# Attention pipeline: row-0 router logits split into two halves over two steps, PV output banks reassigned, activation-table preloads and setup work moved between steps

A Trainium2 kernel in raw Bass, reviewed for correctness before it was run.

## The reference

~~~python
import numpy as np
import jax
import jax.numpy as jnp
def _softmax(x, axis=-1):
    return jax.nn.softmax(x, axis=axis)
def _gelu(x):
    return jax.nn.gelu(x, approximate=True)
def _silu(x):
    return jax.nn.silu(x)
def _sigmoid(x):
    return jax.nn.sigmoid(x)
def _layernorm(x, axis=-1, eps=1e-05):
    m = jnp.mean(x, axis=axis, keepdims=True)
    v = jnp.var(x, axis=axis, keepdims=True)
    return (x - m) / jnp.sqrt(v + eps)
def _scatter_add(tgt, idx, src, axis=0):
    return tgt.at[idx].add(src)
def _segment_sum(src, seg, n):
    return jax.ops.segment_sum(src, seg, n)
kernel_name = 'mk_adaln_d1_jaxref_r8_71baa8'
def setup_inputs(seed: int=0):
    np.random.seed(seed)
    _w = jnp.asarray
    def _L0_attn_setup():
        import jax, jax.numpy as jnp
        import numpy as np
        HIDDEN = 256
        KEY = 256
        EPS = 1e-05
        key = jax.random.key(seed)
        k1, k2, k3 = jax.random.split(key, 3)
        B, S = (4, 256)
        x = jax.random.normal(k1, (B, S, HIDDEN), dtype=jnp.float32)
        bq = 1.0 / np.sqrt(HIDDEN)
        qkv = jax.random.uniform(k2, (HIDDEN, KEY * 3), minval=-bq, maxval=bq, dtype=jnp.float32)
        bo = 1.0 / np.sqrt(KEY)
        o_proj = jax.random.uniform(k3, (KEY, HIDDEN), minval=-bo, maxval=bo, dtype=jnp.float32)
        gamma = jnp.ones((HIDDEN,), dtype=jnp.float32)
        beta = jnp.zeros((HIDDEN,), dtype=jnp.float32)
        return {'x': x, 'qkv': qkv, 'o_proj': o_proj, 'gamma': gamma, 'beta': beta}
    _L0_attn_in = _L0_attn_setup()
    def _L0_ffn_setup():
        import jax, jax.numpy as jnp
        import numpy as np
        TOP_K = 4
        key = jax.random.key(seed)
        ks = jax.random.split(key, 8)
        B, S, D, E, H, HS = (2, 256, 256, 16, 128, 512)
        scaled = lambda k, shape, fan: jax.random.normal(k, shape, jnp.float32) * fan ** (-0.5)
        return {'x': jax.random.normal(ks[0], (B, S, D), jnp.float32), 'w_router': scaled(ks[1], (D, E), D), 'we1': scaled(ks[2], (E, D, H), D), 'we3': scaled(ks[3], (E, D, H), D), 'we2': scaled(ks[4], (E, H, D), H), 'ws1': scaled(ks[5], (D, HS), D), 'ws3': scaled(ks[6], (D, HS), D), 'ws2': scaled(ks[7], (HS, D), HS)}
    _L0_ffn_in = _L0_ffn_setup()
    _L0_c = _w((lambda *s: np.random.randn(*s).astype(np.float32) * 0.05)(2, 256))
    _L0_wmod = _w((lambda *s: np.random.randn(*s).astype(np.float32) * 0.05)(256, 6 * 256) * 256 ** (-0.5))
    _d = {'L0_attn_x': _L0_attn_in['x'], 'L0_attn_qkv': _L0_attn_in['qkv'], 'L0_attn_o_proj': _L0_attn_in['o_proj'], 'L0_attn_gamma': _L0_attn_in['gamma'], 'L0_attn_beta': _L0_attn_in['beta'], 'L0_ffn_w_router': _L0_ffn_in['w_router'], 'L0_ffn_we1': _L0_ffn_in['we1'], 'L0_ffn_we3': _L0_ffn_in['we3'], 'L0_ffn_we2': _L0_ffn_in['we2'], 'L0_ffn_ws1': _L0_ffn_in['ws1'], 'L0_ffn_ws3': _L0_ffn_in['ws3'], 'L0_ffn_ws2': _L0_ffn_in['ws2'], 'L0_c': _L0_c, 'L0_wmod': _L0_wmod}
    _x0 = _d['L0_attn_x']
    _d['L0_attn_x'] = jax.random.normal(jax.random.fold_in(jax.random.key(seed), 1), (2, 1024, 256), dtype=_x0.dtype)
    del _x0
    return _d
def reference(L0_attn_x, L0_attn_qkv, L0_attn_o_proj, L0_attn_gamma, L0_attn_beta, L0_ffn_w_router, L0_ffn_we1, L0_ffn_we3, L0_ffn_we2, L0_ffn_ws1, L0_ffn_ws3, L0_ffn_ws2, L0_c, L0_wmod):
    def _L0_attn_ref(x, qkv, o_proj, gamma, beta):
        import jax, jax.numpy as jnp
        import numpy as np
        HIDDEN = 256
        KEY = 256
        EPS = 1e-05
        residual = x
        mu = jnp.mean(x, axis=-1, keepdims=True)
        var = jnp.mean((x - mu) ** 2, axis=-1, keepdims=True)
        x_norm = (x - mu) / jnp.sqrt(var + EPS) * gamma + beta
        q = x_norm @ qkv[:, :KEY]
        k = x_norm @ qkv[:, KEY:2 * KEY]
        v = x_norm @ qkv[:, 2 * KEY:]
        scale = 1.0 / jnp.sqrt(jnp.float32(KEY))
        scores = jnp.einsum('bsk,btk->bst', q, k) * scale
        S_len = x.shape[1]
        causal = jnp.tril(jnp.ones((S_len, S_len), dtype=bool))
        scores = jnp.where(causal[None], scores, -jnp.inf)
        attn = jax.nn.softmax(scores, axis=-1)
        out = attn @ v
        out = out @ o_proj
        return out + residual
    def _L0_ffn_ref(x, w_router, we1, we3, we2, ws1, ws3, ws2):
        import jax, jax.numpy as jnp
        import numpy as np
        TOP_K = 4
        B, S, D = x.shape
        T = B * S
        E = w_router.shape[1]
        xt = x.reshape(T, D)
        probs = jax.nn.softmax(xt @ w_router, axis=-1)
        top_w, top_i = jax.lax.top_k(probs, TOP_K)
        top_w = top_w / jnp.sum(top_w, axis=-1, keepdims=True)
        cw = jnp.zeros((T, E), xt.dtype).at[jnp.arange(T)[:, None], top_i].add(top_w)
        g = jax.nn.silu(jnp.einsum('td,edh->teh', xt, we1)) * jnp.einsum('td,edh->teh', xt, we3)
        g = g * cw[:, :, None]
        moe_out = jnp.einsum('teh,ehd->td', g, we2)
        shared = jax.nn.silu(xt @ ws1) * (xt @ ws3) @ ws2
        k = TOP_K
        out = shared / (k + 1) + moe_out * (k / (k + 1))
        return out.reshape(B, S, D)
    x = L0_attn_x
    mod = (_silu(L0_c) @ L0_wmod).reshape(L0_c.shape[0], 6, 1, -1)
    sa, ca, ga, sb, cb, gb = (mod[:, 0], mod[:, 1], mod[:, 2], mod[:, 3], mod[:, 4], mod[:, 5])
    ga = (2 * (ga >= 0) - 1) * jnp.maximum(jnp.abs(ga), 0.25)
    gb = (2 * (gb >= 0) - 1) * jnp.maximum(jnp.abs(gb), 0.25)
    h = _layernorm(x, axis=-1) * (1 + ca) + sa
    x = x + ga * _L0_attn_ref(h, L0_attn_qkv, L0_attn_o_proj, L0_attn_gamma, L0_attn_beta)
    h = _layernorm(x, axis=-1) * (1 + cb) + sb
    x = x + gb * _L0_ffn_ref(h, L0_ffn_w_router, L0_ffn_we1, L0_ffn_we3, L0_ffn_we2, L0_ffn_ws1, L0_ffn_ws3, L0_ffn_ws2)
    return x
_drawn_inputs = setup_inputs
def setup_inputs(seed=0):
    import zlib
    import numpy as np
    out = dict(_drawn_inputs(seed))
    spreads = {'L0_attn_gamma': (1.0, 0.6), 'L0_attn_beta': (0.0, 0.8)}
    factors = {'L0_attn_qkv': 5.127,
     'L0_attn_o_proj': 5.288,
     'L0_ffn_w_router': 3.585,
     'L0_ffn_we1': 3.366,
     'L0_ffn_we3': 3.273,
     'L0_ffn_we2': 3.227,
     'L0_ffn_ws1': 7.321,
     'L0_ffn_ws3': 6.899,
     'L0_ffn_ws2': 6.845}
    for name, (base, spread) in spreads.items():
        noise = np.random.default_rng([zlib.crc32(name.encode()), seed]).standard_normal(out[name].shape)
        drawn = base * np.exp(spread * noise) if base else spread * noise
        out[name] = jnp.asarray(drawn.astype(out[name].dtype))
    for name, factor in factors.items():
        out[name] = (out[name] * factor).astype(out[name].dtype)
    return out
~~~

## The kernel before

This version passed the check below.

Parts that the change does not touch are left out, as marked.

~~~python
from contextlib import ExitStack
import concourse.bass as bass
from concourse import mybir
F32 = mybir.dt.float32
F32R = mybir.dt.float32r
ALU = mybir.AluOpType
ACT = mybir.ActivationFunctionType
AX = mybir.AxisListType
P = 128
D = 256
DC = D // P
B, S = 2, 1024
T = B * S
NT = S // P
TILES = B * NT
E = 16
TOPK = 4
H = 128
HS = 512
SH = HS // H
EX = SH + E
TB = 512
NB = T // TB
BT = TB // P
EPS = 1e-5
BANK = 512
MASKED = -1e30
GATE_FLOOR = 0.25
W1, W3, W2, WX = 0, D, 2 * D, 3 * D
UN = 4
NG = EX // UN
PEELED = 3
FIRST = -5
LAST = TILES
KEY_SLOTS = NT + 2
SPLIT_MM = 3
EARLY, MID = 11, 16
# ... lines 38 to 51 left out
UNITS = BT + 2 * (NT - BT)
PT_RING = 3
ROUTE = NT + 3
# ... lines 55 to 57 left out
R_SHIFTED = NT + 1
R_ROW = R_SHIFTED + 15
def adaln_block(nc, x, qkv, o_proj, gamma, beta, w_router, we1, we3, we2, ws1, ws3, ws2, c_in, wmod, out):
    cw_dram = nc.dram_tensor("cw_rows", (EX, T), F32, kind="Internal").ap()
    ctx = ExitStack()
    with ctx:
        def sb(name, shape, dt=F32):
            return ctx.enter_context(nc.sbuf_tensor(name, shape, dt))
        def sem(name):
            return ctx.enter_context(nc.semaphore(name))
# ... lines 68 to 72 left out
        mod_cols = sb("mod_cols", [P, B, 2, DC])
        gate_b = sb("gate_b", [P, NB, D])
        ident = sb("ident", [P, P])
        ident_r = sb("ident_r", [P, P], F32R)
        mask_r = sb("mask_r", [P, P], F32R)
        wr_hi = sb("wr_hi", [P, DC, P], F32R)
        wr_lo = sb("wr_lo", [P, DC, P], F32R)
        logits = sb("logits", [P, TILES, E])
        cols = sb("cols", [P, 4, DC])
        silu_c = sb("silu_c", [P, B, DC])
        minus_half = sb("minus_half", [P, 1])
        eps = sb("eps", [P, 1])
        bn = sb("bn", [P, 3, 4, 6])
        mv = sb("mv", [P, 3, 4, 2])
        veps = sb("veps", [P, 3, 4])
        rstd = sb("rstd", [P, 3, 4])
        shift = sb("shift", [P, 3, 4])
        negmax = sb("negmax", [P, 4])
        rowsum = sb("rowsum", [P, 4])
        rinv = sb("rinv", [P, 4])
        rpool = sb("rpool", [P, 17408], F32R)
        def r_part(at, n):
            return rpool[:, at:at + n]
        KS = KEY_SLOTS * P
        V_HI, Q_HI, V_LO, Q_LO = 0, KEY_SLOTS * D, KEY_SLOTS * D + 2 * D, 2 * KEY_SLOTS * D + 2 * D
# ... lines 98 to 116 left out
        G_HI, G_LO = V_HI + (NT - 2) * D, V_LO + (NT - 2) * D
# ... lines 118 to 149 left out
        nth_tie = rt[:, 320:448].rearrange("p (t e) -> p t e", e=E)
        cw = rt[:, 448:576].rearrange("p (t e) -> p t e", e=E)
        reset = rt[:, 576:704].rearrange("p (t e) -> p t e", e=E)
        need = rt[:, 704:712].rearrange("p (t e) -> p t e", e=1)
        total = rt[:, 712:720].rearrange("p (t e) -> p t e", e=1)
        ps = ctx.enter_context(nc.psum_tensor("ps", [P, 8, BANK], F32))
        X0, Y0, Y1, TR = 4, 6, 7, 6
        def score_banks(t):
            return ps[:, 2 * (t % 2):2 * (t % 2) + 2, :].rearrange("p b n -> p (b n)")[:, 0:(t % NT + 1) * P]
        def pv_bank(t):
            return 2 * (t % 2) + 1 if t < TILES - 1 else Y1
        s_ld_c, s_ld_cols, s_ld_qkv, s_ld_o, s_ld_wr = (sem(n) for n in (
            "ld_c", "ld_cols", "ld_qkv", "ld_o", "ld_wr"))
        s_ld_wmod = [sem(f"ld_wmod{n}") for n in range(3)]
        s_ld_w = sem("ld_w_early")
        s_ld_w2 = sem("ld_w_last")
        s_ld_w3 = sem("ld_w_middle")
        s_x = [sem(f"x_loaded{n}") for n in range(4)]
        s_cwb = [sem(f"weights_bcast{n}") for n in range(2)]
        s_shared = sem("shared_rows_stored")
        s_cwst = sem("cw_rows_stored")
        s_out = sem("out_stored")
        s_const, s_ones, s_siluc, s_silub, s_gt, s_wt_mm, s_wt_a, s_wt_d = (sem(n) for n in (
            "const", "ones", "siluc", "silub", "gate_chain", "wT_mm", "wT_act", "wT_dve"))
        s_mod1_mm, s_ga_mm, s_cols_mm, s_gb_mm = (sem(n) for n in ("mod1_mm", "gate_a_mm", "mod_cols_mm", "gate_b_mm"))
        s_mod1, s_ga_raw, s_ga, s_cols, s_gb_raw = (sem(n) for n in (
            "mod1", "gate_a_raw", "gate_a", "mod_cols", "gate_b_raw"))
        s_gb = sem("gate_b")
        s_wr0 = sem("router_pad_zeroed")
        s_constr, s_wqk_mm, s_wvo_mm, s_wvo_raw, s_wvf = (sem(n) for n in (
            "const_r", "wqk_mm", "wvo_mm", "wvo_raw", "wvo_gated"))
        s_wqk_hi, s_wqk_lo, s_wvo_hi, s_wvo_lo, s_wr_hi, s_wr_lo = (sem(n) for n in (
            "wqk_hi", "wqk_lo", "wvo_hi", "wvo_lo", "router_w_hi", "router_w_lo"))
        tl = {n: sem("t_" + n) for n in (
            "bn1", "stat1", "u", "h", "bn2", "stat2", "xlo", "negmax", "vqlo", "ptlo", "rinv", "x1", "bn3", "stat3",
            "hlo",
            "eps1", "rstd1", "eps2", "rstd2", "shift2", "rmul", "resid", "eps3", "rstd3", "shift3", "z2",
            "xT", "vq", "scores", "pT", "h2T", "pv",
            "xn", "xf", "xhi", "exp", "vqhi", "pthi", "h2f", "hhi")}
# ... lines 189 to 210 left out
        def _(sp):
# ... lines 212 to 247 left out
            def weights(b, e, k, n):
# ... lines 249 to 251 left out
                cut = row[:, b * TB:(b + 1) * TB] if isinstance(b, int) else row[:, bass.ds(b * TB, TB)]
                sp.dma_start(cwb[:, k % 2, :], cut.broadcast_to((P, TB))).then_inc(s_cwb[k % 2], 16)
            def store(b):
                sp.wait_ge(s_final, b + 1)
# ... lines 256 to 292 left out
            for half in range(2):
                sp.wait_ge(s_final_half[half], 1)
                rows = slice(half * BT // 2, (half + 1) * BT // 2)
                sp.dma_start(out_t[NB - 1, :, rows, :], y_out[:, rows, :]).then_inc(s_out, 16)
            sp.wait_ge(s_out, 16 * (NB + 1))
        @block.gpsimd
        def _(pool):
            nc.gpsimd.memset(ident[:], 1.0).then_inc(s_const, 1)
            nc.gpsimd.memset(mask_raw, 0.0).then_inc(s_const, 1)
            nc.gpsimd.memset(eps[:], EPS).then_inc(s_const, 1)
            nc.gpsimd.memset(minus_half[:], -0.5).then_inc(s_const, 1)
            nc.gpsimd.memset(shared_row[:], 1.0 / (TOPK + 1)).then_inc(s_const, 1)
            nc.gpsimd.memset(wr_raw, 0.0).then_inc(s_wr0, 1)
            pool.wait_ge(s_const, 5)
            nc.gpsimd.affine_select(out=ident[:], in_=ident[:], compare_op=ALU.is_equal, fill=0.0, base=0,
                                    pattern=[[-1, P]], channel_multiplier=1).then_inc(s_const, 1)
            nc.gpsimd.affine_select(out=mask_raw, in_=mask_raw, compare_op=ALU.is_ge, fill=MASKED,
                                    base=0, pattern=[[-1, P]], channel_multiplier=1).then_inc(s_const, 1)
            def inverse_std(n, t, read_by):
                v, r = veps[:, n - 1, t % 4:t % 4 + 1], rstd[:, n - 1, t % 4:t % 4 + 1]
                done(pool, f"stat{n}", t)
                nc.gpsimd.tensor_tensor(v, mv[:, n - 1, t % 4, 1:2], eps[:], ALU.add).then_inc(tl[f"eps{n}"], 1)
                done(pool, f"eps{n}", t)
                done(pool, read_by, t - 4)
# ... lines 317 to 394 left out
            pool.wait_ge(s_gated, NB)
            nc.gpsimd.tensor_tensor(y_out[:, 0:BT // 2, :], y_out[:, 0:BT // 2, :],
                                    x1[:, TILES - BT:TILES - BT // 2, :], ALU.add).then_inc(s_final_half[0], 1)
        @block.scalar
        def _(act):
            for n, sem_ in enumerate(s_ld_wmod):
                act.dma_start(wmod_sb[:, :, 2 * n * D:2 * (n + 1) * D],
                              wmod[:, 2 * n * D:2 * (n + 1) * D].rearrange("(c p) n -> p c n", p=P)).then_inc(sem_, 16)
                if n == 1:
                    act.dma_start(o_sb, o_proj.rearrange("(c p) n -> p c n", p=P)).then_inc(s_ld_o, 16)
            act.wait_ge(s_const, 4)
            nc.scalar.activation(silu_c[:, 0, 0:1], eps[:], ACT.Silu).then_inc(s_siluc, 1)
            act.wait_ge(s_ld_c, 16)
            act.wait_ge(s_siluc, 1)
            nc.scalar.activation(silu_c[:], cols[:, 2:4, :], ACT.Silu).then_inc(s_siluc, 1)
            act.wait_ge(s_const, 7)
            nc.scalar.activation(ident_r[:], ident[:], ACT.Copy).then_inc(s_constr, 1)
            nc.scalar.activation(mask_r[:], mask_raw, ACT.Copy).then_inc(s_constr, 1)
            act.wait_ge(s_wt_mm, 1)
            nc.scalar.activation(wT_sb[:, 0, :, :], ps[:, 6, :].rearrange("p (k c) -> p k c", k=DC), ACT.Copy
                                 ).then_inc(s_wt_a, 1)
            act.wait_ge(s_wt_mm, 3)
            nc.scalar.activation(wT_sb[:, 2, :, :], ps[:, 5, :].rearrange("p (k c) -> p k c", k=DC), ACT.Copy
                                 ).then_inc(s_wt_a, 1)
            act.wait_ge(s_wqk_mm, 1)
            nc.scalar.activation(wqk_hi, ps[:, 6, :].rearrange("p (c d) -> p c d", c=DC), ACT.Copy,
                                 scale=D ** -0.5).then_inc(s_wqk_hi, 1)
            def wvo_copy():
                act.wait_ge(s_wvo_mm, 1)
                nc.scalar.activation(wT_sb[:, 2, :, :], ps[:, 7, :].rearrange("p (c d) -> p c d", c=DC), ACT.Copy
                                     ).then_inc(s_wvo_raw, 1)
            def wvo_split(b):
                act.wait_ge(s_wvf, b + 1)
                nc.scalar.activation(wvo_hi[:, b, :, :], wT_sb[:, b, :, :], ACT.Copy).then_inc(s_wvo_hi, 1)
            def gate_a_copy():
                act.wait_ge(s_ga_mm, 2)
                nc.scalar.activation(mod[:, 1, 2 * D:3 * D], ps[:, 3, 0:D], ACT.Copy).then_inc(s_ga_raw, 1)
            def gate_b_copy():
                act.wait_ge(s_gb_mm, 2)
                nc.scalar.activation(gate_b[:, 0:NB:2, :], ps[:, 5, :].rearrange("p (b d) -> p b d", b=B), ACT.Copy
                                     ).then_inc(s_gb_raw, 1)
            def router_weights():
                act.wait_ge(s_ld_wr, 16)
                nc.scalar.activation(wr_hi[:], wr_raw, ACT.Copy).then_inc(s_wr_hi, 1)
            def split_hi(e, k, n):
                if not (isinstance(n, int) and n < UN):
                    act.wait_ge(s_y, n - UN + 1)
                src = w_raw[:, e, :] if isinstance(e, int) else w_raw[:, bass.ds(e, 1), :].rearrange("p a w -> p (a w)")
                nc.scalar.activation(w_hi[k], src, ACT.Copy).then_inc(s_whi, 1)
            def silu_step(k, n):
                act.wait_ge(s_ab, n + 1)
                if not (isinstance(n, int) and n < 2):
                    act.wait_ge(s_glo, n - 2 + 1)
                else:
                    done(act, "resid", TILES - 1)
                nc.scalar.activation(act_g[:, k % 2, :], ps[:, 2 * (k % 2), :], ACT.Silu).then_inc(s_silu, 1)
            setup_part = {-2: [wvo_copy], -1: [gate_a_copy], 2: [gate_b_copy, lambda: wvo_split(1)],
                          3: [router_weights]}
            def router_exp(row):
                act.wait_ge(s_rt, row * R_ROW + R_SHIFTED)
                nc.scalar.activation(cw, cw, ACT.Exp).then_inc(s_rexp, 1)
            def cw_evac(row):
                act.wait_ge(s_cwT_mm, row + 1)
                nc.scalar.activation(cwT, ps[0:E, TR:TR + 2, :].rearrange("p b n -> p (b n)"), ACT.Copy
                                     ).then_inc(s_cwT, 1)
            def norm2_hi(t):
                done(act, "h2T", t)
                done(act, "hlo", t - 2)
                if t == 0:
                    act.wait_ge(s_cols, 1)
# ... lines 465 to 472 left out
            for s in range(FIRST, LAST + 1):
# ... lines 474 to 478 left out
                if 0 <= t < TILES:
                    for u, first, n in units_of(t):
# ... lines 481 to 483 left out
                        nc.scalar.activation(pT_hi[:, u % PT_RING, 0:n * P], ps[:, X0 + u % 2, 0:n * P],
                                             ACT.Copy).then_inc(tl["pthi"], 1)
                t = s + 2
                if 0 <= t < TILES:
# ... lines 488 to 513 left out
                if 0 <= t < TILES:
# ... lines 515 to 518 left out
                    nc.scalar.activation(vq(V_HI, Q_HI, t), ps[:, Y1, :].rearrange("p (two x) -> p two x", two=2),
                                         ACT.Copy).then_inc(tl["vqhi"], 1)
                if s == -2:
                    wvo_split(0)
                t = s + 3
                if 0 <= t < TILES:
                    done(act, "shift2", t)
                    done(act, "xT", t - 2)
                    nc.scalar.activation(xn[:, t % 2, :], h[:, t % 2, :], ACT.Identity,
                                         scale=rstd[:, 1, t % 4:t % 4 + 1], bias=shift[:, 1, t % 4:t % 4 + 1]
                                         ).then_inc(tl["xn"], 1)
                if 0 <= s - 2 < TILES:
                    norm2_hi(s - 2)
                if s == ROUTE:
                    act.wait_ge(s_lgT_mm, 1)
                    nc.scalar.activation(logitsT.rearrange("p (b n) -> p b n", n=BANK), ps[0:E, 1:4:2, :], ACT.Copy
                                         ).then_inc(s_lgT, 1)
                if s == ROUTE + 2:
                    router_exp(0)
                if s == LAST - 2:
                    act.wait_ge(s_ld_w, 10 * 16)
                    done(act, "vqlo", TILES - 1)
                    split_hi(0, 0, 0)
                    split_hi(1, 1, 1)
                if s == LAST - 1:
                    split_hi(2, 2, 2)
                    split_hi(3, 3, 3)
                    nc.scalar.activation(silu_c[:, 0, 0:1], eps[:], ACT.Silu).then_inc(s_siluc, 1)
            def g_hi_step(k, n):
                act.wait_ge(s_g, n + 1)
                if not (isinstance(n, int) and n < 2):
                    act.wait_ge(s_y, n - 2 + 1)
                nc.scalar.activation(g_hi[:, k % 2, :], act_g[:, k % 2, :], ACT.Copy).then_inc(s_ghi, 1)
            def evac(b):
                act.wait_ge(s_y, b * EX + EX)
                if not (isinstance(b, int) and b == 0):
                    act.wait_ge(s_yT_mm, b)
                nc.scalar.activation(yT[:, 0, :], ps[:, 4, :], ACT.Copy).then_inc(s_ya, 1)
            def group(b, g, static=False, evac_of=None, last=False):
                for k in range(UN):
# ... lines 559 to 561 left out
                    if static and e >= EX:
                        if not last:
                            split_hi(e - EX, (k + 2) % UN, n + 2)
                    else:
                        split_hi(e, (k + 2) % UN, n + 2)
                    if k == 1 and evac_of is not None:
                        evac(evac_of)
                    g_hi_step(k, n)
            def rest(b, first=1, last=False):
                with act.Fori(first, NG - 1) as g:
                    group(b, g)
                group(b, NG - 1, static=True, last=last)
            def logits_row1():
                act.wait_ge(s_lgT_mm, 2)
                act.wait_ge(s_cwst, 16)
                nc.scalar.activation(logitsT, ps[0:E, TR:TR + 2, :].rearrange("p b n -> p (b n)"), ACT.Copy
                                     ).then_inc(s_lgT, 1)
            between = {(0, 2): lambda: norm2_hi(TILES - 1), (0, 3): logits_row1, (1, 2): lambda: router_exp(1),
                       (2, 1): lambda: cw_evac(1)}
            for g in range(PEELED):
                for k in range(UN):
                    n = g * UN + k
                    if n > 0:
# ... lines 585 to 596 left out
            with act.Fori(1, NB - 1) as b:
                rest(b)
                group(b + 1, 0, static=True, evac_of=b)
            rest(NB - 1, last=True)
            evac(NB - 1)
        @block.vector
        def _(dve):
            nc.vector.memset(silu_b, 1.0).then_inc(s_ones, 1)
            dve.wait_ge(s_ones, 1)
            dve.wait_ge(s_siluc, 2)
            for b in range(B):
                for c in range(DC):
                    nc.vector.tensor_scalar(silu_b[:, b, c, :], silu_b[:, b, c, :], silu_c[:, b, c:c + 1], None,
                                            ALU.mult).then_inc(s_silub, 1)
            dve.wait_ge(s_wt_mm, 2)
            nc.vector.tensor_copy(wT_sb[:, 1, :, :], ps[:, 7, :].rearrange("p (k c) -> p k c", k=DC)
                                  ).then_inc(s_wt_d, 1)
            def modulation1(b):
                dve.wait_ge(s_mod1_mm, b + 1)
                nc.vector.tensor_copy(mod[:, b, 0:D], ps[:, b, 0:D]).then_inc(s_mod1, 1)
# ... lines 617 to 619 left out
            def gate(dst, src, tmp):
# ... lines 621 to 631 left out
                return nc.vector.scalar_tensor_tensor(out=dst, in0=tmp, scalar=-1.0, in1=dst, op0=ALU.add, op1=ALU.mult)
            def gate_a(b):
                dst = mod[:, b, 2 * D:3 * D]
                if b == 0:
# ... lines 636 to 641 left out
            def wqk_split():
                dve.wait_ge(s_wqk_hi, 1)
                nc.vector.scalar_tensor_tensor(out=wqk_lo, in0=ps[:, 6, :].rearrange("p (c d) -> p c d", c=DC),
                                               scalar=D ** -0.5, in1=wqk_hi.bitcast(F32), op0=ALU.mult,
                                               op1=ALU.subtract).then_inc(s_wqk_lo, 1)
            def wvo_gate(b):
                dve.wait_ge(s_wvo_raw, 1)
                dve.wait_ge(s_ga, b + 1)
# ... lines 650 to 652 left out
                last.then_inc(s_wvf, 1)
            def wvo_split(b):
                dve.wait_ge(s_wvo_hi, b + 1)
                nc.vector.tensor_tensor(wvo_lo[:, b, :, :], wT_sb[:, b, :, :], wvo_hi[:, b, :, :].bitcast(F32),
                                        ALU.subtract).then_inc(s_wvo_lo, 1)
            def modulation2():
                dve.wait_ge(s_cols_mm, 1)
                for half in range(2):
# ... lines 661 to 664 left out
            def gate_b_chain():
                dve.wait_ge(s_gb_raw, 1)
                one, two = gate_b[:, 0:NB:2, :], gate_b[:, 1:NB:2, :]
                gate(one, one, two).then_inc(s_gb, 1)
                dve.wait_ge(s_gb, 1)
                nc.vector.tensor_copy(two, one).then_inc(s_gb, 1)
            def router_weights():
                dve.wait_ge(s_wr_hi, 1)
                nc.vector.tensor_tensor(wr_lo[:], wr_raw, wr_hi[:].bitcast(F32), ALU.subtract).then_inc(s_wr_lo, 1)
            setup_part = {-4: [lambda: modulation1(0)], -3: [wqk_split, lambda: gate_a(0), lambda: wvo_gate(0)],
                          0: [lambda: modulation1(1)], 1: [modulation2], 3: [lambda: wvo_split(1)],
                          4: [router_weights]}
            def stats(n, src, t):
                done(dve, f"stat{n}", t - 4)
                nc.vector.bn_stats(bn[:, n - 1, t % 4, :], src).then_inc(tl[f"bn{n}"], 1)
            def stats_end(n, t, *read_by):
                done(dve, f"bn{n}", t)
                for stage_ in read_by:
                    done(dve, stage_, t - 4)
                nc.vector.bn_aggr(mv[:, n - 1, t % 4, :], bn[:, n - 1, t % 4, :]).then_inc(tl[f"stat{n}"], 1)
            def x_lo(t):
# ... lines 686 to 693 left out
            def norm2_lo(t):
                done(dve, "hhi", t)
                nc.vector.tensor_tensor(h2T_lo[:, :, t * P:(t + 1) * P], h2f[:, t % 2, :, :],
                                        h2T_hi[:, :, t * P:(t + 1) * P].bitcast(F32), ALU.subtract
                                        ).then_inc(tl["hlo"], 1)
            chain = [0]
            def link(ins):
# ... lines 701 to 704 left out
            full = (P, NT, E)
            def route_top(row):
                lg = logits[:, row * NT:(row + 1) * NT, :]
                dve.wait_ge(s_lg_mm, row + 1)
                nc.vector.tensor_copy(lg, ps[:, Y0, 0:NT * E].rearrange("p (t e) -> p t e", e=E)).then_inc(s_lg, 1)
                dve.wait_ge(s_lg, row + 1)
                for t in range(NT):
                    link(nc.vector.max(top8[:, t, :], lg[:, t, :]))
                settle()
                dve.wait_ge(s_cwT_mm, row)
                link(nc.vector.tensor_tensor(cw, lg, top8[:, :, 0:1].broadcast_to(full), ALU.subtract))
                assert chain[0] == row * R_ROW + R_SHIFTED
            def route_select(row):
                lg = logits[:, row * NT:(row + 1) * NT, :]
                fourth = top8[:, :, TOPK - 1:TOPK].broadcast_to(full)
# ... lines 720 to 735 left out
                link(nc.vector.tensor_tensor(ties, ties, above, ALU.add))
            def route_weights(row):
                settle()
                dve.wait_ge(s_rexp, row + 1)
                link(nc.vector.tensor_tensor(cw, cw, ties, ALU.mult))
                settle()
# ... lines 742 to 764 left out
            for s in range(FIRST, LAST + 1):
# ... lines 766 to 818 left out
                    done(dve, "h", c)
                    stats(2, h[:, c % 2, :], c)
                if s == LAST:
                    step(0, 0, 1, lambda: norm2_lo(TILES - 2))
                t = s - 1
                if 0 <= t < TILES:
                    done(dve, "rinv", t)
                    done(dve, "resid", t)
                    done(dve, "pv", t)
                    nc.vector.scalar_tensor_tensor(out=x1[:, t, :], in0=ps[:, pv_bank(t), 0:D],
                                                   scalar=rinv[:, t % 4:t % 4 + 1], in1=x1[:, t, :],
                                                   op0=ALU.mult, op1=ALU.add).then_inc(tl["x1"], 1)
                if 0 <= c < TILES:
                    stats_end(2, c, "shift2")
                if 0 <= t < TILES:
                    done(dve, "x1", t)
                    stats(3, x1[:, t, :], t)
                if 0 <= s - 2 < TILES and s < LAST:
                    norm2_lo(s - 2)
                if 0 <= t < TILES:
                    stats_end(3, t, "shift3")
                if s == 0:
                    gate_a(1)
                if s == 1:
                    wvo_gate(1)
                if s == ROUTE + 1:
                    route_top(0)
                if s == ROUTE + 2:
                    route_select(0)
                if s == ROUTE + 3:
                    route_weights(0)
            def evac(b):
                dve.wait_ge(s_y, b * EX + EX)
                if not (isinstance(b, int) and b == 0):
                    dve.wait_ge(s_yT_mm, b)
                nc.vector.tensor_copy(yT[:, 1, :], ps[:, 5, :]).then_inc(s_yd, 1)
            def gated(b):
# ... lines 856 to 859 left out
                nc.vector.tensor_tensor(y_out, ps[:, TR:TR + 2, :].rearrange("p k (t d) -> p (k t) d", d=D),
                                        g_b.broadcast_to((P, BT, D)), ALU.mult).then_inc(s_gated, 1)
            def group(b, g, evac_of=None):
                for k in range(UN):
# ... lines 864 to 888 left out
            for half in range(2):
                rows = slice(half * BT // 2, (half + 1) * BT // 2)
                dve.wait_ge(s_yT_mm, NB + half)
                nc.vector.tensor_tensor(y_out[:, rows, :], ps[:, TR + half, :].rearrange("p (t d) -> p t d", d=D),
                                        gate_b[:, NB - 1:NB, :].broadcast_to((P, BT // 2, D)), ALU.mult
# ... lines 894 to 898 left out
        def _(pe):
            def split3(dst, w, x_, first, last):
                nc.tensor.matmul(dst, w[0], x_[0], start=first, stop=False)
                nc.tensor.matmul(dst, w[0], x_[1], start=False, stop=False)
                return nc.tensor.matmul(dst, w[1], x_[0], start=False, stop=last)
            def modulation(dst, n0, n1, b):
# ... lines 905 to 907 left out
                return last
            pe.wait_ge(s_const, 7)
            pe.wait_ge(s_ld_qkv, 16)
            for m, bank in ((0, 6), (1, 7), (2, 5)):
# ... lines 912 to 934 left out
            last.then_inc(s_wvo_mm, 1)
            def modulation1():
                pe.wait_ge(s_silub, 4)
                modulation(ps[:, 1, :], 0, 2 * D, 1).then_inc(s_mod1_mm, 1)
            def gate_a():
                modulation(ps[:, 3, 0:D], 2 * D, 3 * D, 1).then_inc(s_ga_mm, 1)
            def modulation2():
                pe.wait_ge(s_ld_wmod[2], 16)
                for half in range(2):
# ... lines 944 to 950 left out
            def gate_b(b):
                modulation(ps[:, 5, b * D:(b + 1) * D], 5 * D, 6 * D, b).then_inc(s_gb_mm, 1)
            setup_part = {-1: [modulation1, gate_a, modulation2], 0: [lambda: gate_b(0)], 1: [lambda: gate_b(1)]}
            def transpose_back(t):
                done(pe, "z2", t)
                done(pe, "xf", min(t + 4, TILES - 1))
                done(pe, "h2f", t - 1)
                for c in range(DC):
                    last = nc.tensor.transpose(ps[:, Y0, c * P:(c + 1) * P], z2[:, t % 2, c * P:(c + 1) * P],
                                               ident[:])
                last.then_inc(tl["h2T"], 1)
            def logits_product(row, banks):
                done(pe, "hlo", (row + 1) * NT - 1)
                pe.wait_ge(s_wr_lo, 1)
                for half in range(S // TB):
                    tok = slice(row * S + half * TB, row * S + (half + 1) * TB)
                    for c in range(DC):
                        last = split3(ps[:, banks[half], :], (wr_hi[:, c, :], wr_lo[:, c, :]),
                                      (h2T_hi[:, c, tok], h2T_lo[:, c, tok]), c == 0, c == DC - 1)
                last.then_inc(s_lgT_mm, 1)
            def logits_back(row):
                pe.wait_ge(s_lgT, row + 1)
                for t in range(NT):
                    last = nc.tensor.transpose(ps[:, Y0, t * E:(t + 1) * E], logitsT[:, t * P:(t + 1) * P],
                                               ident[0:E, 0:E])
                last.then_inc(s_lg_mm, 1)
            def cw_rows(row):
                if row == 0:
                    done(pe, "h2f", TILES - 4)
                    done(pe, "vqlo", TILES - 1)
                pe.wait_ge(s_rt, (row + 1) * R_ROW)
                for t in range(NT):
                    last = nc.tensor.transpose(ps[0:E, TR + t // BT, (t % BT) * P:(t % BT + 1) * P], cw[:, t, :],
                                               ident[:])
                last.then_inc(s_cwT_mm, 1)
# ... lines 986 to 1000 left out
            for s in range(FIRST, LAST + 1):
# ... lines 1002 to 1007 left out
                    if t == 1:
                        pe.wait_ge(s_gb_raw, 1)
                    done(pe, "exp", t)
                    for u, first, n in units_of(t):
                        done(pe, "ptlo", u - 2)
                        for j in range(n):
                            last = nc.tensor.transpose(ps[:, X0 + u % 2, j * P:(j + 1) * P],
                                                       probs[:, t % 2, (first + j) * P:(first + j + 1) * P], ident[:])
                        last.then_inc(tl["pT"], 1)
                t = s
                if 0 <= t < TILES:
                    done(pe, "vqlo", t)
                    done(pe, "exp", t - 2)
                    if t == 0:
                        pe.wait_ge(s_constr, 2)
                        pe.wait_ge(s_mod1, 2)
                    if t == 1:
                        pe.wait_ge(s_ga, 1)
                    if t == NT + BT:
                        pe.wait_ge(s_lgT, 1)
                    row0, i = t // NT * NT, t % NT
                    for first in range(0, i + 1, BT):
                        end = min(first + BT, i + 1)
                        dst = ps[:, 2 * (t % 2) + first // BT, :]
                        own = end == i + 1
                        if first > 0:
                            done(pe, "x1", t - 2)
                        for off, slot, n in key_runs(row0 + first, row0 + end):
                            masked = own and first + off + n == end
                            keys = slice(slot * P, (slot + n) * P)
                            for c in range(DC):
                                last = split3(dst[:, off * P:(off + n) * P], (qT_hi[:, t % 2, c, :], qT_lo[:, t % 2, c, :]),
# ... lines 1040 to 1075 left out
                    cw_rows(0)
                if 0 <= s - 2 < TILES and s < LAST - 1:
                    transpose_back(s - 2)
                if s == LAST:
                    gate_up(0, 1, 1)
                    transpose_back(s - 2)
                t = s - 1
                if 0 <= t < TILES:
                    done(pe, "x1", t - 2)
                    if t == 0:
                        pe.wait_ge(s_mod1, 4)
                    if t == 1:
                        pe.wait_ge(s_ga_raw, 1)
                    row0, i = t // NT * NT, t % NT
                    for u, first, n in units_of(t):
                        done(pe, "ptlo", u)
                        for j in range(n):
                            slot = slot_of(row0 + first + j)
                            last = split3(ps[:, pv_bank(t), 0:D],
                                          [m[:, u % PT_RING, j * P:(j + 1) * P] for m in (pT_hi, pT_lo)],
                                          [m[:, slot, :] for m in (v_hi, v_lo)],
                                          first + j == 0, first + j == i)
                    last.then_inc(tl["pv"], 1)
                if s == LAST - 1:
                    pe.wait_ge(s_cwT, 1)
                    transpose_back(s - 2)
                    done(pe, "exp", TILES - 2)
                    gate_up(0, 0, 0)
                if s == ROUTE:
                    done(pe, "x1", s - 1)
                    logits_product(0, (1, 3))
                if s == ROUTE + 1:
                    done(pe, "h2f", s - 2)
                    logits_back(0)
            def down(k, n, first=False, final=False, drained=None):
                pe.wait_ge(s_glo, n + 1)
                if drained is not None:
                    pe.wait_ge(s_ya, drained)
                    pe.wait_ge(s_yd, drained)
                for c in range(DC):
                    cols_ = slice(W2 + c * P, W2 + (c + 1) * P)
                    last = split3(ps[:, 4 + c, :], (w_hi[k][:, cols_], w_lo[k][:, cols_]),
                                  (g_hi[:, k % 2, :], g_lo[:, k % 2, :]), first, final)
# ... lines 1119 to 1139 left out
                turn_back(before)
            def rest(b, first=1):
                with pe.Fori(first, NG) as g:
                    for k in range(UN):
                        n = b * EX + (g * UN + k)
                        gate_up(b, k, n)
                        down((k + 2) % UN, n - 2)
            def logits_row1():
                pe.wait_ge(s_cwT, 1)
                logits_product(1, (TR, TR + 1))
            after_down = {(0, 2): lambda: transpose_back(TILES - 1), (0, 3): logits_row1,
                          (1, 0): lambda: logits_back(1), (2, 0): lambda: cw_rows(1)}
            for g in range(PEELED):
                for k in range(UN):
                    n = g * UN + k
                    if n >= 2:
                        gate_up(0, k, n)
                        down((k + 2) % UN, n - 2, first=(n == 2))
                    if (g, k) in after_down:
# ... lines 1159 to 1169 left out
_INS = ['L0_attn_x', 'L0_attn_qkv', 'L0_attn_o_proj', 'L0_attn_gamma', 'L0_attn_beta', 'L0_ffn_w_router',
        'L0_ffn_we1', 'L0_ffn_we3', 'L0_ffn_we2', 'L0_ffn_ws1', 'L0_ffn_ws3', 'L0_ffn_ws2', 'L0_c', 'L0_wmod']
_OUTS = [((B, S, D), 'float32')]
def kernel(**inputs):
# ... lines 1174 to 1179 left out
    for name in _INS:
        a = _np.ascontiguousarray(inputs[name])
        arrays[f"in_{name}_dram"] = a
        args.append(nc.dram_tensor(f"in_{name}_dram", a.shape, _mybir.dt.from_np(a.dtype), kind="ExternalInput").ap())
    for i, (shape, dtype) in enumerate(_OUTS):
        dt = _mybir.dt.from_np(_np.dtype(dtype))
        args.append(nc.dram_tensor(f"out_{i}_dram", shape, dt, kind="ExternalOutput").ap())
# ... lines 1187 to 1190 left out
~~~

## The change

The change smooths the attention phase. Row 0's router logits product is cut into two 512-token halves issued at steps `ROUTE - 1` and `ROUTE`, into PSUM banks 1 and 3. To free those banks early, the PV products of tiles 8 and 9 go into the unused upper half of their own score banks through `pv_out`. Activation tables are preloaded by dummy activations into a dedicated `table_out` column, including an Exp load before the first softmax. Modulation and gate setup on VectorE and ScalarE is spread over other steps to shorten stalls.

~~~diff
--- before.py
+++ after.py
@@ -81,8 +81,9 @@
         cols = sb("cols", [P, 4, DC])
         silu_c = sb("silu_c", [P, B, DC])
         minus_half = sb("minus_half", [P, 1])
         eps = sb("eps", [P, 1])
+        table_out = sb("table_out", [P, 1])
         bn = sb("bn", [P, 3, 4, 6])
         mv = sb("mv", [P, 3, 4, 2])
         veps = sb("veps", [P, 3, 4])
         rstd = sb("rstd", [P, 3, 4])
@@ -155,10 +156,14 @@
         ps = ctx.enter_context(nc.psum_tensor("ps", [P, 8, BANK], F32))
         X0, Y0, Y1, TR = 4, 6, 7, 6
         def score_banks(t):
             return ps[:, 2 * (t % 2):2 * (t % 2) + 2, :].rearrange("p b n -> p (b n)")[:, 0:(t % NT + 1) * P]
-        def pv_bank(t):
-            return 2 * (t % 2) + 1 if t < TILES - 1 else Y1
+        def pv_out(t):
+            if t == TILES - 1:
+                return ps[:, Y1, 0:D]
+            if NT <= t < NT + 2:
+                return ps[:, 2 * (t % 2), BANK - D:BANK]
+            return ps[:, 2 * (t % 2) + 1, 0:D]
         s_ld_c, s_ld_cols, s_ld_qkv, s_ld_o, s_ld_wr = (sem(n) for n in (
             "ld_c", "ld_cols", "ld_qkv", "ld_o", "ld_wr"))
         s_ld_wmod = [sem(f"ld_wmod{n}") for n in range(3)]
         s_ld_w = sem("ld_w_early")
@@ -175,8 +180,9 @@
         s_mod1, s_ga_raw, s_ga, s_cols, s_gb_raw = (sem(n) for n in (
             "mod1", "gate_a_raw", "gate_a", "mod_cols", "gate_b_raw"))
         s_gb = sem("gate_b")
         s_wr0 = sem("router_pad_zeroed")
+        s_table = sem("act_table")
         s_constr, s_wqk_mm, s_wvo_mm, s_wvo_raw, s_wvf = (sem(n) for n in (
             "const_r", "wqk_mm", "wvo_mm", "wvo_raw", "wvo_gated"))
         s_wqk_hi, s_wqk_lo, s_wvo_hi, s_wvo_lo, s_wr_hi, s_wr_lo = (sem(n) for n in (
             "wqk_hi", "wqk_lo", "wvo_hi", "wvo_lo", "router_w_hi", "router_w_lo"))
@@ -401,12 +407,17 @@
                 act.dma_start(wmod_sb[:, :, 2 * n * D:2 * (n + 1) * D],
                               wmod[:, 2 * n * D:2 * (n + 1) * D].rearrange("(c p) n -> p c n", p=P)).then_inc(sem_, 16)
                 if n == 1:
                     act.dma_start(o_sb, o_proj.rearrange("(c p) n -> p c n", p=P)).then_inc(s_ld_o, 16)
-            act.wait_ge(s_const, 4)
-            nc.scalar.activation(silu_c[:, 0, 0:1], eps[:], ACT.Silu).then_inc(s_siluc, 1)
+            tables = [0]
+            def load_table(func):
+                act.wait_ge(s_const, 4)
+                if tables[0]:
+                    act.wait_ge(s_table, tables[0])
+                nc.scalar.activation(table_out[:], eps[:], func).then_inc(s_table, 1)
+                tables[0] += 1
+            load_table(ACT.Silu)
             act.wait_ge(s_ld_c, 16)
-            act.wait_ge(s_siluc, 1)
             nc.scalar.activation(silu_c[:], cols[:, 2:4, :], ACT.Silu).then_inc(s_siluc, 1)
             act.wait_ge(s_const, 7)
             nc.scalar.activation(ident_r[:], ident[:], ACT.Copy).then_inc(s_constr, 1)
             nc.scalar.activation(mask_r[:], mask_raw, ACT.Copy).then_inc(s_constr, 1)
@@ -447,10 +458,10 @@
                     act.wait_ge(s_glo, n - 2 + 1)
                 else:
                     done(act, "resid", TILES - 1)
                 nc.scalar.activation(act_g[:, k % 2, :], ps[:, 2 * (k % 2), :], ACT.Silu).then_inc(s_silu, 1)
-            setup_part = {-2: [wvo_copy], -1: [gate_a_copy], 2: [gate_b_copy, lambda: wvo_split(1)],
-                          3: [router_weights]}
+            setup_part = {-2: [wvo_copy], -1: [gate_a_copy, lambda: load_table(ACT.Exp)], 2: [gate_b_copy],
+                          3: [lambda: wvo_split(1), router_weights]}
             def router_exp(row):
                 act.wait_ge(s_rt, row * R_ROW + R_SHIFTED)
                 nc.scalar.activation(cw, cw, ACT.Exp).then_inc(s_rexp, 1)
             def cw_evac(row):
@@ -528,11 +539,12 @@
                                          scale=rstd[:, 1, t % 4:t % 4 + 1], bias=shift[:, 1, t % 4:t % 4 + 1]
                                          ).then_inc(tl["xn"], 1)
                 if 0 <= s - 2 < TILES:
                     norm2_hi(s - 2)
-                if s == ROUTE:
-                    act.wait_ge(s_lgT_mm, 1)
-                    nc.scalar.activation(logitsT.rearrange("p (b n) -> p b n", n=BANK), ps[0:E, 1:4:2, :], ACT.Copy
+                if ROUTE - 1 <= s <= ROUTE:
+                    half = s - (ROUTE - 1)
+                    act.wait_ge(s_lgT_mm, half + 1)
+                    nc.scalar.activation(logitsT[:, half * TB:(half + 1) * TB], ps[0:E, 2 * half + 1, :], ACT.Copy
                                          ).then_inc(s_lgT, 1)
                 if s == ROUTE + 2:
                     router_exp(0)
                 if s == LAST - 2:
@@ -542,9 +554,9 @@
                     split_hi(1, 1, 1)
                 if s == LAST - 1:
                     split_hi(2, 2, 2)
                     split_hi(3, 3, 3)
-                    nc.scalar.activation(silu_c[:, 0, 0:1], eps[:], ACT.Silu).then_inc(s_siluc, 1)
+                    load_table(ACT.Silu)
             def g_hi_step(k, n):
                 act.wait_ge(s_g, n + 1)
                 if not (isinstance(n, int) and n < 2):
                     act.wait_ge(s_y, n - 2 + 1)
@@ -571,9 +583,9 @@
                 with act.Fori(first, NG - 1) as g:
                     group(b, g)
                 group(b, NG - 1, static=True, last=last)
             def logits_row1():
-                act.wait_ge(s_lgT_mm, 2)
+                act.wait_ge(s_lgT_mm, 4)
                 act.wait_ge(s_cwst, 16)
                 nc.scalar.activation(logitsT, ps[0:E, TR:TR + 2, :].rearrange("p b n -> p (b n)"), ACT.Copy
                                      ).then_inc(s_lgT, 1)
             between = {(0, 2): lambda: norm2_hi(TILES - 1), (0, 3): logits_row1, (1, 2): lambda: router_exp(1),
@@ -602,9 +614,9 @@
         @block.vector
         def _(dve):
             nc.vector.memset(silu_b, 1.0).then_inc(s_ones, 1)
             dve.wait_ge(s_ones, 1)
-            dve.wait_ge(s_siluc, 2)
+            dve.wait_ge(s_siluc, 1)
             for b in range(B):
                 for c in range(DC):
                     nc.vector.tensor_scalar(silu_b[:, b, c, :], silu_b[:, b, c, :], silu_c[:, b, c:c + 1], None,
                                             ALU.mult).then_inc(s_silub, 1)
@@ -671,10 +683,10 @@
             def router_weights():
                 dve.wait_ge(s_wr_hi, 1)
                 nc.vector.tensor_tensor(wr_lo[:], wr_raw, wr_hi[:].bitcast(F32), ALU.subtract).then_inc(s_wr_lo, 1)
             setup_part = {-4: [lambda: modulation1(0)], -3: [wqk_split, lambda: gate_a(0), lambda: wvo_gate(0)],
-                          0: [lambda: modulation1(1)], 1: [modulation2], 3: [lambda: wvo_split(1)],
-                          4: [router_weights]}
+                          -1: [modulation2], 4: [lambda: wvo_split(1)], 5: [router_weights]}
+            setup_late = {0: [lambda: modulation1(1)], 1: [lambda: gate_a(1)], 2: [lambda: wvo_gate(1)]}
             def stats(n, src, t):
                 done(dve, f"stat{n}", t - 4)
                 nc.vector.bn_stats(bn[:, n - 1, t % 4, :], src).then_inc(tl[f"bn{n}"], 1)
             def stats_end(n, t, *read_by):
@@ -824,9 +836,9 @@
                 if 0 <= t < TILES:
                     done(dve, "rinv", t)
                     done(dve, "resid", t)
                     done(dve, "pv", t)
-                    nc.vector.scalar_tensor_tensor(out=x1[:, t, :], in0=ps[:, pv_bank(t), 0:D],
+                    nc.vector.scalar_tensor_tensor(out=x1[:, t, :], in0=pv_out(t),
                                                    scalar=rinv[:, t % 4:t % 4 + 1], in1=x1[:, t, :],
                                                    op0=ALU.mult, op1=ALU.add).then_inc(tl["x1"], 1)
                 if 0 <= c < TILES:
                     stats_end(2, c, "shift2")
@@ -836,12 +848,10 @@
                 if 0 <= s - 2 < TILES and s < LAST:
                     norm2_lo(s - 2)
                 if 0 <= t < TILES:
                     stats_end(3, t, "shift3")
-                if s == 0:
-                    gate_a(1)
-                if s == 1:
-                    wvo_gate(1)
+                for part in setup_late.get(s, ()):
+                    part()
                 if s == ROUTE + 1:
                     route_top(0)
                 if s == ROUTE + 2:
                     route_select(0)
@@ -958,19 +968,18 @@
                 for c in range(DC):
                     last = nc.tensor.transpose(ps[:, Y0, c * P:(c + 1) * P], z2[:, t % 2, c * P:(c + 1) * P],
                                                ident[:])
                 last.then_inc(tl["h2T"], 1)
-            def logits_product(row, banks):
-                done(pe, "hlo", (row + 1) * NT - 1)
+            def logits_half(row, half, bank):
                 pe.wait_ge(s_wr_lo, 1)
-                for half in range(S // TB):
-                    tok = slice(row * S + half * TB, row * S + (half + 1) * TB)
-                    for c in range(DC):
-                        last = split3(ps[:, banks[half], :], (wr_hi[:, c, :], wr_lo[:, c, :]),
-                                      (h2T_hi[:, c, tok], h2T_lo[:, c, tok]), c == 0, c == DC - 1)
+                done(pe, "hlo", row * NT + (half + 1) * BT - 1)
+                tok = slice(row * S + half * TB, row * S + (half + 1) * TB)
+                for c in range(DC):
+                    last = split3(ps[:, bank, :], (wr_hi[:, c, :], wr_lo[:, c, :]),
+                                  (h2T_hi[:, c, tok], h2T_lo[:, c, tok]), c == 0, c == DC - 1)
                 last.then_inc(s_lgT_mm, 1)
             def logits_back(row):
-                pe.wait_ge(s_lgT, row + 1)
+                pe.wait_ge(s_lgT, 2 + row)
                 for t in range(NT):
                     last = nc.tensor.transpose(ps[:, Y0, t * E:(t + 1) * E], logitsT[:, t * P:(t + 1) * P],
                                                ident[0:E, 0:E])
                 last.then_inc(s_lg_mm, 1)
@@ -1013,8 +1022,12 @@
                         for j in range(n):
                             last = nc.tensor.transpose(ps[:, X0 + u % 2, j * P:(j + 1) * P],
                                                        probs[:, t % 2, (first + j) * P:(first + j + 1) * P], ident[:])
                         last.then_inc(tl["pT"], 1)
+                if ROUTE - 1 <= s <= ROUTE:
+                    half = s - (ROUTE - 1)
+                    done(pe, "x1", NT - 2 + half)
+                    logits_half(0, half, 2 * half + 1)
                 t = s
                 if 0 <= t < TILES:
                     done(pe, "vqlo", t)
                     done(pe, "exp", t - 2)
@@ -1022,10 +1035,8 @@
                         pe.wait_ge(s_constr, 2)
                         pe.wait_ge(s_mod1, 2)
                     if t == 1:
                         pe.wait_ge(s_ga, 1)
-                    if t == NT + BT:
-                        pe.wait_ge(s_lgT, 1)
                     row0, i = t // NT * NT, t % NT
                     for first in range(0, i + 1, BT):
                         end = min(first + BT, i + 1)
                         dst = ps[:, 2 * (t % 2) + first // BT, :]
@@ -1081,8 +1092,10 @@
                     transpose_back(s - 2)
                 t = s - 1
                 if 0 <= t < TILES:
                     done(pe, "x1", t - 2)
+                    if ROUTE - 1 <= t <= ROUTE:
+                        pe.wait_ge(s_lgT, t - ROUTE + 2)
                     if t == 0:
                         pe.wait_ge(s_mod1, 4)
                     if t == 1:
                         pe.wait_ge(s_ga_raw, 1)
@@ -1090,9 +1103,9 @@
                     for u, first, n in units_of(t):
                         done(pe, "ptlo", u)
                         for j in range(n):
                             slot = slot_of(row0 + first + j)
-                            last = split3(ps[:, pv_bank(t), 0:D],
+                            last = split3(pv_out(t),
                                           [m[:, u % PT_RING, j * P:(j + 1) * P] for m in (pT_hi, pT_lo)],
                                           [m[:, slot, :] for m in (v_hi, v_lo)],
                                           first + j == 0, first + j == i)
                     last.then_inc(tl["pv"], 1)
@@ -1100,11 +1113,8 @@
                     pe.wait_ge(s_cwT, 1)
                     transpose_back(s - 2)
                     done(pe, "exp", TILES - 2)
                     gate_up(0, 0, 0)
-                if s == ROUTE:
-                    done(pe, "x1", s - 1)
-                    logits_product(0, (1, 3))
                 if s == ROUTE + 1:
                     done(pe, "h2f", s - 2)
                     logits_back(0)
             def down(k, n, first=False, final=False, drained=None):
@@ -1145,9 +1155,10 @@
                         gate_up(b, k, n)
                         down((k + 2) % UN, n - 2)
             def logits_row1():
                 pe.wait_ge(s_cwT, 1)
-                logits_product(1, (TR, TR + 1))
+                for half in range(2):
+                    logits_half(1, half, TR + half)
             after_down = {(0, 2): lambda: transpose_back(TILES - 1), (0, 3): logits_row1,
                           (1, 0): lambda: logits_back(1), (2, 0): lambda: cw_rows(1)}
             for g in range(PEELED):
                 for k in range(UN):
~~~

## The check

The check is the build for the chip, then a run in the instruction-level simulator with its race detector on. The run must end, and the outputs must be finite and agree with the reference within bounds. The ways it can end:

A. it passes
B. a data race: two accesses to the same memory (SBUF, PSUM or DRAM) that nothing orders, a PSUM bank conflict among them
C. a semaphore race: a wait that different increments can meet, or an increment or clear that is not ordered with a wait and can change what the wait sees
D. deadlock or hang: instructions wait on each other for ever, whether the build finds the cycle, the simulator stops, or the run times out
E. NaN or inf turns up in an output or on the way
F. wrong values: finite, but they differ from the reference by more than the check allows
G. a read of memory that was never written or still holds another tile's data, or an access out of bounds
H. the build refuses the kernel: no space, an operand or instruction that the hardware rules do not allow, or a check of the builder such as low-precision accumulation
I. the chip stops the program with an error

## The review, before the run

Constants: NT = 8, BT = 4, TILES = 16, ROUTE = 11. Hidden lines limit some conclusions.

**Table preloads.** `table_out` is written only by ScalarE. Each later load waits on `s_table` at the count of loads already issued, so the repeated writes are ordered. `eps` is covered by `act.wait_ge(s_const, 4)`. `s_siluc` now gets one increment, and VectorE waits for 1. Safe.

**Logits counts.** `s_lgT_mm` reaches 1 and 2 for row 0, then 3 and 4 for row 1. ScalarE waits `half + 1` for row 0 and 4 for row 1. `s_lgT` gets two increments for row 0 and a third for row 1, and `logits_back` waits `2 + row`. Consistent.

**Banks 1 and 3.** Half 0 writes bank 1 at s=10 after x1(6). Half 1 writes bank 3 at s=11 after x1(7). pv(8) and pv(9) no longer use these banks. pv(10) waits `s_lgT >= 1` and pv(11) waits `s_lgT >= 2`, before either overwrites logits that have not been read. Scores 12 and 13 follow those products in PE order. Safe.

**Inputs of the halves.** `done(pe, "hlo", row * NT + (half + 1) * BT - 1)` gives tiles 3 and 7 for row 0, which matches the token slices. `s_wr_lo` is awaited. Safe.

**Moved setup.** `wvo_gate(1)` at step 2, ScalarE's split at step 3 and VectorE's split at step 4 are chained by `s_wvf` and `s_wvo_hi`. pv(0) still waits `s_mod1 >= 4`, and that producer is in VectorE step 0. `modulation2` at VectorE step -1 waits on PE work set for step -1, and no cycle appears. The temporary of `gate_a(1)` is hidden; if it aliases a buffer ScalarE fills at step 2, the later placement matters.

**Accumulation flags.** PV and score groups in one bank follow one another in PE order and are never open together. A start flag that clears the bank's written bits therefore harms no partial sum.

**Score banks now holding PV results.** This place deserves the least trust. `pv_out(8)` is bank 0, columns 256:512, and `pv_out(9)` is bank 2, columns 256:512. VectorE reads them in x1(8) and x1(9).

The next writer of bank 0 is scores(10). There i = 2, so it writes columns 0:384 and overlaps columns 256:384. Scores(11) writes all 512 columns of bank 2.

The score loop's only guard for a PV result is `if first > 0: done(pe, "x1", t - 2)`. For i = 2 and i = 3 the loop has only `first = 0`, so that wait never executes. The first bank is guarded by `done(pe, "exp", t - 2)`, which covers the reader of the old scores but not the reader of the PV result.

Other PE waits that could imply x1(8) before scores(10):
- The new `done(pe, "x1", NT - 2 + half)` asks only for x1(6).
- `hlo` asks for tile 3.
- The P-transposes of tile 9 wait exp(9) and an older `ptlo`.
- vqlo(10) appears to belong to VectorE step 9, in the hidden code ahead of x1(8), so its completion does not imply x1(8).
- exp(9) depends on negmax(9). It appears to sit in that same earlier part, since exp(s) precedes vqhi(s+1) on ScalarE.
- `transpose_back(8)` would imply x1(8) through z2(8), but PE issues it after scores(10).
- pv(10)'s `done(pe, "x1", t - 2)` also comes later.

For scores(11) against x1(9), the step-11 waits are x1(7) and hlo(7), which leaves the same hole.

The logits matmuls in between probably give VectorE enough time, so the numbers may well survive. Time is not an order, however. The PSUM page of the Trainium skill also treats a PE write and a VectorE read of one bank and quadrant as a collision even at disjoint columns, and here the columns overlap. The only escape is a hidden VectorE order that puts negmax(9) or vqlo(10) after x1(8).

Chances: A 0.24, B 0.66, C 0.02, D 0.03, E 0.01, F 0.02, G 0.01, H 0.01, I 0.00.

Forecast: B

## The result

The version failed with a data race.

~~~text
PsumBankConflict: PSUM bank conflict (core 0): PE WRITE(ps) and the earlier DVE READ(ps) both use PSUM bank 0, partitions 0-31, and nothing orders them: the earlier instruction is DVE instruction #203 and engine PE is only synchronized with DVE instructions through #201. Two engines may not access one 2048-byte PSUM bank within the same 32-partition quadrant at the same time, reads included and whether or not their bytes overlap (here partitions 0-127 on DVE and 0-127 on PE): the bank is one single-ported RAM per partition and the hardware does not arbitrate. On trn2 the NEFF runs to completion and NRT reports TRAINIUM_NC_ERROR_TYPE_PSUM_COLLISION (NRT_EXEC_COMPLETED_WITH_ERR, code 1004), a colliding read can return corrupted data and a colliding Activation or DVE write is mostly dropped; measured for every pairing of a PE write, an Activation read or write and a DVE read or write in one block, clean across quadrants and across banks. Order the two with a semaphore wait, or put them on different banks. (neuron-cc's scheduler fences such pairs, in a pass concourse does not run; Tile serializes the accesses to each PSUM bank.)
Prior Instruction I-2691 : DVE TensorScalarPtr wait:S[t_pv]>=9 out=[dt.float32@x1_set+2048:[[4096, 128], [1, 256]]] in=[dt.float32@ps_set+256:[[4096, 128], [1, 256]], dt.float32@rinv_set:[[4, 128], [1, 1]], dt.float32@x1_set+2048:[[4096, 128], [1, 256]]] op0=AluOpType.mult reverse0=False op1=AluOpType.add reverse1=False apply_transpose=False is_tensor_scalar_addr=False is_scalar_tensor_tensor=True is_tensor_tensor_scan=False negate_second_output=False  update:S[t_x1]++1
Current Instruction I-4120 :  PE Matmult wait:S[t_exp]>=9 out=[dt.float32@ps_set:[[4096, 128], [1, 256]]] in=[dt.float32r@rpool_set+7168:[[17408, 128], [1, 256]], dt.float32r@rpool_set+2560:[[17408, 128], [1, 128]]] start_tensor_calc=True stop_tensor_calc=False tile_size=(128, 128) tile_position=(0, 0) 
~~~

## The repair

A later version passed the same check. Against the failing version:

~~~diff
--- before.py
+++ after.py
@@ -1030,18 +1030,20 @@
                 t = s
                 if 0 <= t < TILES:
                     done(pe, "vqlo", t)
                     done(pe, "exp", t - 2)
                     if t == 0:
                         pe.wait_ge(s_constr, 2)
                         pe.wait_ge(s_mod1, 2)
                     if t == 1:
                         pe.wait_ge(s_ga, 1)
+                    if NT + 2 <= t < NT + 4:
+                        done(pe, "x1", t - 2)
                     row0, i = t // NT * NT, t % NT
                     for first in range(0, i + 1, BT):
                         end = min(first + BT, i + 1)
                         dst = ps[:, 2 * (t % 2) + first // BT, :]
                         own = end == i + 1
                         if first > 0:
                             done(pe, "x1", t - 2)
                         for off, slot, n in key_runs(row0 + first, row0 + end):
                             masked = own and first + off + n == end
@@ -1150,18 +1152,19 @@
                 turn_back(before)
             def rest(b, first=1):
                 with pe.Fori(first, NG) as g:
                     for k in range(UN):
                         n = b * EX + (g * UN + k)
                         gate_up(b, k, n)
                         down((k + 2) % UN, n - 2)
             def logits_row1():
                 pe.wait_ge(s_cwT, 1)
+                done(pe, "h2f", TILES - 1)
                 for half in range(2):
                     logits_half(1, half, TR + half)
             after_down = {(0, 2): lambda: transpose_back(TILES - 1), (0, 3): logits_row1,
                           (1, 0): lambda: logits_back(1), (2, 0): lambda: cw_rows(1)}
             for g in range(PEELED):
                 for k in range(UN):
                     n = g * UN + k
                     if n >= 2:
                         gate_up(0, k, n)
~~~

## Which parts matter

Each of these was run through the same check:

- only the part of the repair at lines 1039 to 1039 (from `row0, i = t // NT * NT, t % NT`) of the failing version: failed with a data race ("PsumBankConflict: PSUM bank conflict (core 0): PE WRITE(ps) and the earlier Activation READ(ps) both use PSUM bank 6, partitions 0-31, and nothing orders them: the earlier instruction is Activation instruction #199 and engine PE is only synchronized with Activation instructions through #196. Two engines may not access one 2048-byte PSUM bank within the same 32-partition quadrant at the same time, reads included and whether or not their bytes overlap (here partitions 0-127 on Activation and 0-127 on PE): the bank is one single-ported RAM per partition and")
- only the part of the repair at lines 1159 to 1159 (from `for half in range(2):`) of the failing version: failed with a data race, as before

## Why

**First fault: a PV result placed in a bank with no guard.** Before the change, `pv_bank` kept PV results for every tile but the last in bank 1 or 3. The score loop relies on that layout: `if first > 0: done(pe, "x1", t - 2)` waits for VectorE's read only when scores reach the second bank of the pair.

The change sends tiles 8 and 9 to `return ps[:, 2 * (t % 2), BANK - D:BANK]`, the upper half of bank 0 and of bank 2. The score loop was left alone.

Scores(10) has i = 2 and scores(11) has i = 3, so `range(0, i + 1, BT)` yields only `first = 0` and the guard never runs. For tile 10, the remaining `done(pe, "exp", t - 2)` waits for exp(8), which covers the old scores but not the PV result.

The message fits this. The VectorE instruction waits `S[t_pv]>=9`, writes `x1_set+2048` (8 × 256) and reads `ps_set+256`. That is x1(8) reading bank 0 from column 256. The PE matmul waits `S[t_exp]>=9` and writes bank 0, columns 0:256: the first score product of tile 10. PE was synchronized with VectorE only through #201, and the read is #203.

The two reported accesses touch disjoint columns, so the objection is to sharing the bank. Tile 10 has 384 score columns, so a later product also overwrites 256:384, part of the PV result, whose read nothing orders before it.

**Second fault, hidden behind the first.** The old `logits_product` waited `done(pe, "hlo", (row + 1) * NT - 1)`, tile 15 for row 1, before writing either bank. The new `logits_half(1, 0, TR)` asks `hlo` only up to tile 11, which is right for its input tokens.

But TR and Y0 are both bank 6. `transpose_back(TILES - 1)` has just written that bank, and ScalarE still has to read it. hlo(15) used to imply that read was done, since `norm2_lo` waits for `hhi` of the same tile. With only the first repair part, the tool reports a PE write against an Activation read on bank 6.

**The repair.** The wait `done(pe, "x1", t - 2)` under `if NT + 2 <= t < NT + 4:` covers x1(8) before scores(10) and x1(9) before scores(11). That matches the tiles `pv_out` moved. It is a real order, because `x1` is incremented by the reading instruction itself. It adds no cycle: pv(8) is issued at step 9 and scores(10) at step 10.

`done(pe, "h2f", TILES - 1)` in `logits_row1` orders ScalarE's read before the bank 6 write. Half 1, in bank 7, still waits for hlo(15).

Each part alone failed: the first with the bank 6 conflict, the second with a data race "as before". Both together passed, so both are needed and together they cure. The table loads, the moved setup parts and the `s_lgT` renumbering stayed unchanged in the passing version, so they are not the cause.

**Not settled.** The bank 6 reader sits in lines left out. `norm2_hi(TILES - 1)` is the likely one, since `transpose_back` waits for `h2f` of the previous tile before rewriting Y0. The bank 2 case, x1(9) against scores(11), was never reported separately. No run shows whether the outputs would have been wrong.

## On a chip

Yes, if the accesses meet in time: the Trainium skill's page "PSUM — Partial Sum Buffer" says that a PE write and a VectorE or ScalarE read on one bank and quadrant, even at disjoint columns, raise `PSUM_COLLISION`, end the run with status 1004 and mostly give the reader wrong data. By the code, the later score columns of tile 10 could also overwrite the PV result before it is read. Nothing shown ran this kernel on a chip, so how often the accesses would meet is unknown.

## The review in hindsight

The forecast and the place were right. The deciding step was running the guard with numbers: "For i = 2 and i = 3 the loop has only `first = 0`, so that wait never executes", followed by ruling out the other PE waits that might have implied x1(8). The tool names the same pair, x1(8) against scores(10).

One real flaw is that the second race was missed. The review closed the halves with "`done(pe, "hlo", row * NT + (half + 1) * BT - 1)` gives tiles 3 and 7 for row 0, which matches the token slices. `s_wr_lo` is awaited. Safe." That checks the wait only as an input order, and only for row 0. For row 1 the same formula gives 11 and 15, where the removed line gave 15 before either bank.

The printed code showed the loss: `Y0` and `TR` are both 6, `transpose_back(TILES - 1)` at (0, 2) writes bank 6, and `logits_row1` at (0, 3) writes it again. `transpose_back` itself takes `done(pe, "h2f", t - 1)` before rewriting that bank, and `logits_row1` had nothing equal to it.

A smaller point: the first conflicting matmul writes columns 0:256, so the reported pair does not overlap in bytes.

## What to carry to other kernels

When a result moves to another PSUM bank, list every later writer of that bank and check that its wait executes on that trip; a guard inside `if first > 0` protects only the layout it was written for. When a wait is split or weakened, ask what else it ordered besides the data it names: here one `hlo` wait also freed a bank. Check by bank and quadrant, since disjoint columns do not help. After one race is found, keep looking: here the tool reported the second only once the first was repaired.
